# A change to a kernel

A Trainium2 kernel in Tile for eight cores. Each change is traced through the code before it is run; then its result is given, and at the end why.

## The inputs

From the reference program:

~~~python
kernel_name = 'mk_adaln_d1_jaxref_r8_2682d9'
_drawn_inputs = setup_float32
def setup_float32(seed: int=0):
    np.random.seed(seed)
    _w = jnp.asarray
    def _L0_attn_setup():
        import jax, jax.numpy as jnp
        import numpy as np
        DIM_IN, DIM_K, DIM_V, NH = (128, 128, 128, 16)
        DK, DV = (DIM_K // NH, DIM_V // NH)
        key = jax.random.key(0)
        kx, kq, kk, kv = jax.random.split(key, 4)
        x = jax.random.normal(kx, (4, 256, DIM_IN), dtype=jnp.float32)
        Wq = jax.random.normal(kq, (DIM_K, DIM_IN), dtype=jnp.float32) / np.sqrt(DIM_IN)
        Wk = jax.random.normal(kk, (DK, DIM_IN), dtype=jnp.float32) / np.sqrt(DIM_IN)
        Wv = jax.random.normal(kv, (DV, DIM_IN), dtype=jnp.float32) / np.sqrt(DIM_IN)
        return {'x': x, 'Wq': Wq, 'Wk': Wk, 'Wv': Wv}
    _L0_attn_in = _L0_attn_setup()
    def _L0_ffn_setup():
        import jax, jax.numpy as jnp
        import numpy as np
        TOP_K = 2
        key = jax.random.key(0)
        ks = jax.random.split(key, 6)
        B, T, H, E, F = (2, 256, 128, 8, 512)
        s = 0.02
        return {'hidden_states': jax.random.normal(ks[0], (B, T, H), dtype=jnp.float32), 'router_w': jax.random.normal(ks[1], (E, H), dtype=jnp.float32) * s, 'w1': jax.random.normal(ks[2], (E, F, H), dtype=jnp.float32) * s, 'b1': jax.random.normal(ks[3], (E, F), dtype=jnp.float32) * s, 'w2': jax.random.normal(ks[4], (E, H, F), dtype=jnp.float32) * s, 'b2': jax.random.normal(ks[5], (E, H), dtype=jnp.float32) * s}
    _L0_ffn_in = _L0_ffn_setup()
    _L0_c = _w((lambda *s: np.random.randn(*s).astype(np.float32) * 0.05)(8, 128))
    _L0_wmod = _w((lambda *s: np.random.randn(*s).astype(np.float32) * 0.05)(128, 6 * 128) * 128 ** (-0.5))
    _d = {'L0_attn_x': _L0_attn_in['x'], 'L0_attn_Wq': _L0_attn_in['Wq'], 'L0_attn_Wk': _L0_attn_in['Wk'], 'L0_attn_Wv': _L0_attn_in['Wv'], 'L0_ffn_router_w': _L0_ffn_in['router_w'], 'L0_ffn_w1': _L0_ffn_in['w1'], 'L0_ffn_b1': _L0_ffn_in['b1'], 'L0_ffn_w2': _L0_ffn_in['w2'], 'L0_ffn_b2': _L0_ffn_in['b2'], 'L0_c': _L0_c, 'L0_wmod': _L0_wmod}
    _x0 = _d['L0_attn_x']
    _d['L0_attn_x'] = jax.random.normal(jax.random.fold_in(jax.random.key(0), 1), (8, 512, 128), dtype=_x0.dtype)
    del _x0
    return _d
def setup_float32(seed=0):
    import zlib
    import numpy as np
    out = dict(_drawn_inputs(seed))
    spreads = {}
    factors = {'L0_ffn_router_w': 6.366,
     'L0_ffn_w1': 6.052,
     'L0_ffn_b1': 8.0,
     'L0_ffn_w2': 5.951,
     'L0_ffn_b2': 8.0}
    for name, (base, spread) in spreads.items():
        noise = np.random.default_rng([zlib.crc32(name.encode()), seed]).standard_normal(out[name].shape)
        drawn = base * np.exp(spread * noise) if base else spread * noise
        out[name] = jnp.asarray(drawn.astype(out[name].dtype))
    for name, factor in factors.items():
        out[name] = (out[name] * factor).astype(out[name].dtype)
    return out
def setup_inputs():
    return {k: jnp.asarray(v).astype(jnp.bfloat16) for k, v in setup_float32(0).items()}
~~~

## The kernel

This version passes the check below.

~~~python
import dataclasses
from contextlib import ExitStack
from concourse import mybir
import concourse.bass as bass
from concourse.masks import make_identity
from concourse.replica_groups import get_cc_xor_peer_info
AF = mybir.ActivationFunctionType
ALU = mybir.AluOpType
BF = mybir.dt.bfloat16
F32 = mybir.dt.float32
I32 = mybir.dt.int32
U32 = mybir.dt.uint32
SCALE = 8.0 ** -0.5
EPS = 1e-5
BOUND = 70.0
GU = 6
def input_shard_spec():
    cores = ("core_a", "core_b", "hbm")
    return {"L0_attn_x": (cores, None, None), "L0_c": (cores, None)}
def kernel(tc, ins, outs):
    nc = tc.nc
    out = outs[0]
    with (
        tc.tile_pool(name="const", bufs=1) as cp,
        tc.tile_pool(name="work", bufs=1) as wp,
        tc.tile_pool(name="pp", bufs=6) as pp,
        tc.tile_pool(name="dp", bufs=1, space=bass.MemoryType.DRAM) as dp,
        tc.tile_pool(name="ps_av", bufs=1, space=bass.MemoryType.PSUM) as ps_av,
        tc.tile_pool(name="ps_mm", bufs=1, space=bass.MemoryType.PSUM) as ps_mm,
    ):
        def mm_tile():
            return ps_mm.tile([128, 512], F32, name="mm")
        def av_tile():
            return ps_av.tile([128, 512], F32, name="av")
        sc_stack = ExitStack()
        ps_sc = sc_stack.enter_context(tc.tile_pool(name="ps_sc", bufs=3, space=bass.MemoryType.PSUM))
        def sc_tile():
            return ps_sc.tile([128, 1024], F32, name="sc")
        def body(stack):
            nc.scalar.preload_act_table_set("natural_log_exp_and_others")
            xt = cp.tile([128, 4, 128], BF, name="xt")
            x_d = ins["L0_attn_x"][0]
            nc.sync.dma_start(out=xt[:, 0:2, :], in_=x_d[0:256, :].rearrange("(p t) d -> p t d", t=2))
            c_col = cp.tile([128, 1], BF, name="c_col")
            nc.sync.dma_start(out=c_col[:], in_=ins["L0_c"][0:1, :].rearrange("o p -> p o"))
            wmod = cp.tile([128, 768], BF, name="wmod")
            nc.sync.dma_start(out=wmod[:], in_=ins["L0_wmod"][:, :])
            nc.sync.dma_start(out=xt[:, 2:4, :], in_=x_d[256:512, :].rearrange("(t p) d -> p t d", t=2))
            wk = cp.tile([8, 128], BF, name="wk")
            nc.sync.dma_start(out=wk[:], in_=ins["L0_attn_Wk"][:, :])
            wq = cp.tile([128, 128], BF, name="wq")
            nc.sync.dma_start(out=wq[:], in_=ins["L0_attn_Wq"][:, :])
            wv = cp.tile([8, 128], BF, name="wv")
            nc.sync.dma_start(out=wv[:], in_=ins["L0_attn_Wv"][:, :])
            rw = cp.tile([8, 128], BF, name="rw")
            nc.sync.dma_start(out=rw[:], in_=ins["L0_ffn_router_w"][:, :])
            b2n = cp.tile([8, 128], BF, name="b2n")
            nc.sync.dma_start(out=b2n[:], in_=ins["L0_ffn_b2"][:, :])
            w1t0 = cp.tile([128, 8, 512], BF, name="w1t0")
            w2t0 = cp.tile([128, 4, 8, 128], BF, name="w2t0")
            b1z = cp.tile([128, 8, 512], BF, name="b1z")
            ident = cp.tile([128, 128], BF, name="ident")
            make_identity(nc, ident[:])
            wqT = cp.tile([128, 152], BF, name="wqT")
            nc.gpsimd.memset(wqT[:, 128:152], 0.0)
            wkT = cp.tile([128, 128], BF, name="wkT")
            nc.gpsimd.memset(wkT[:], 0.0)
            vz = cp.tile([128, 4, 48], BF, name="vz")
            nc.gpsimd.memset(vz[:], 0.0)
            nc.gpsimd.memset(vz[:, :, 24:25], 1.0)
            epsc = cp.tile([128, 1], F32, name="epsc")
            nc.gpsimd.memset(epsc[:], EPS)
            identf = cp.tile([128, 128], F32, name="identf")
            nc.gpsimd.tensor_copy(identf[:], ident[:])
            mhalf = cp.tile([128, 2], F32, name="mhalf")
            nc.gpsimd.memset(mhalf[:], -0.5)
            iot = cp.tile([128, 8], F32, name="iot")
            nc.gpsimd.iota(iot[:], pattern=[[1, 8]], base=0, channel_multiplier=0, allow_small_or_imprecise_dtypes=True)
            pidx = cp.tile([128, 1], I32, name="pidx")
            nc.gpsimd.iota(pidx[:], pattern=[[1, 1]], base=0, channel_multiplier=1)
            econ = cp.tile([128, 128], F32, name="econ")
            nc.gpsimd.affine_select(econ[:], identf[:], pattern=[[0, 128]], compare_op=ALU.not_equal, fill=-1.0, base=-127, channel_multiplier=1)
            nc.gpsimd.memset(econ[:, 127:128], 0.0)
            onesf = cp.tile([128, 128], F32, name="onesf")
            nc.gpsimd.memset(onesf[:], 1.0)
            xn2f = [wp.tile([128, 2, 128], F32, name=f"xn2f{h}") for h in range(2)]
            wb = [wp.tile([128, 2, 128], BF, name=f"wb{h}") for h in range(2)]
            for h in range(2):
                nc.gpsimd.memset(xn2f[h][:, :, 127:128], 1.0)
                nc.gpsimd.memset(wb[h][:], 0.0)
            ones16 = cp.tile([128, 17], F32, name="ones16")
            nc.gpsimd.memset(ones16[:], 1.0)
            nc.gpsimd.affine_select(ones16[:, 0:16], ones16[:, 0:16], pattern=[[-8, 16]], compare_op=ALU.is_ge, fill=0.0, base=0, channel_multiplier=1)
            nc.gpsimd.affine_select(ones16[:, 0:16], ones16[:, 0:16], pattern=[[8, 16]], compare_op=ALU.is_ge, fill=0.0, base=7, channel_multiplier=-1)
            b2r = cp.tile([128, 128], BF, name="b2r")
            nc.gpsimd.memset(b2r[:], 0.0)
            nc.gpsimd.memset(b1z[:].rearrange("p e f -> p (e f)").bitcast(F32), 0.0)
            w1r = ins["L0_ffn_w1"].rearrange("e f z -> (e f) z")
            w1o = w1t0[:].rearrange("p e f -> p (e f)").unsqueeze(1)
            for i in range(2):
                nc.sync.dma_start_transpose(out=w1o[:, :, 2048 * i:2048 * i + 2048], in_=w1r[2048 * i:2048 * i + 2048, :])
            w2r = ins["L0_ffn_w2"].rearrange("e h f -> (e h) f")
            w2o = w2t0[:].rearrange("p t e h -> p t (e h)")
            for i in range(2):
                nc.sync.dma_start_transpose(out=w2o[:, :, 512 * i:512 * i + 512], in_=w2r[512 * i:512 * i + 512, :])
            nc.sync.dma_start(out=b1z[127:128, :, :], in_=ins["L0_ffn_b1"].rearrange("(o e) f -> o e f", o=1))
            wg16 = cp.tile([128, 2, 128], BF, name="wg16")
            for a in range(2):
                base = wmod[:, 256 + 16 * a:256 + 16 * a + 128]
                nc.gpsimd.tensor_copy(
                    wg16[:, a, :].rearrange("p (g h d) -> p g h d", g=4, h=2),
                    dataclasses.replace(base, ap=[base.ap[0], [32, 4], [8, 2], [1, 16]]))
            mv = wp.tile([128, 4, 2], F32, name="mv1")
            rs1 = wp.tile([128, 4], F32, name="rs1")
            lnv = wp.tile([128, 4], F32, name="lnv")
            xn = wp.tile([128, 4, 128], BF, name="xn")
            hT = wp.tile([128, 512], BF, name="hT")
            kT = wp.tile([128, 512], BF, name="kT")
            qT = [wp.tile([128, 512], BF, name=f"qT{j}") for j in range(4)]
            def stats(t):
                st = wp.tile([128, 6], F32, name=f"st1{t}")
                nc.vector.bn_stats(st[:], xt[:, t, :])
                return st
            def rstd(a):
                s = slice(2 * a, 2 * a + 2)
                nc.scalar.activation(lnv[:, s], mv[:, s, 1], AF.Ln, bias=epsc[:])
                nc.scalar.activation(rs1[:, s], lnv[:, s], AF.Exp, scale=-0.5)
            def norm(t):
                nc.vector.tensor_scalar(xn[:, t, :], xt[:, t, :], mv[:, t, 0:1], rs1[:, t:t + 1], op0=ALU.subtract, op1=ALU.mult)
            def spin(o, n):
                nc.tensor.matmul(o[:, 0:n], lhsT=warm[:, 0:128], rhs=warm[:, 0:n], start=True, stop=True)
            def proj(o, w, half):
                nc.tensor.matmul(o, lhsT=w, rhs=hT[:, 256 * half:256 * half + 256], start=True, stop=True)
            def wqv(j):
                return wqT[:, 8 * j:8 * j + 128]
            with tc.manual_schedule(engines={mybir.EngineType.DVE}):
                warm = cp.tile([128, 512], BF, name="warm")
                nc.vector.memset(warm[:], 0.0)
                pj = sc_tile()
                for i in range(14):
                    spin(pj[:], 256)
                st = [stats(t) for t in range(2)]
                nc_ = wp.tile([128, 1], F32, name="nc_")
                nc.vector.tensor_scalar(nc_[:], c_col[:], -1.0, 80.0, op0=ALU.mult, op1=ALU.min)
                for t in range(2):
                    nc.vector.bn_aggr(mv[:, t, :], st[t][:])
                ec = wp.tile([128, 1], F32, name="ec")
                nc.scalar.activation(ec[:], nc_[:], AF.Exp)
                rstd(0)
                ec1 = wp.tile([128, 1], F32, name="ec1")
                nc.vector.tensor_scalar(ec1[:], ec[:], 1.0, None, op0=ALU.add)
                rc = wp.tile([128, 1], F32, name="rc")
                nc.vector.reciprocal(rc[:], ec1[:])
                sc = wp.tile([128, 1], BF, name="sc")
                nc.vector.tensor_tensor(sc[:], rc[:], c_col[:], op=ALU.mult)
                for t in range(2):
                    norm(t)
                pm, pw = mm_tile(), av_tile()
                pwb = pw[:].bitcast(BF)
                for i in range(2):
                    nc.tensor.matmul(pm[:, i:i + 1], lhsT=wmod[:, 128 * i:128 * i + 128], rhs=sc[:], start=True, stop=True)
                sa = cp.tile([128, 1], F32, name="sa")
                ca1 = cp.tile([128, 1], F32, name="ca1")
                nc.vector.tensor_scalar(ca1[:], pm[:, 1:2], 1.0, None, op0=ALU.add)
                nc.vector.tensor_copy(sa[:], pm[:, 0:1])
                pt = [sc_tile(), sc_tile()]
                def xpose(a):
                    ptb = pt[a][:].bitcast(BF)
                    for k in range(2):
                        nc.tensor.transpose(ptb[:, 128 * k:128 * k + 128], xn[:, 2 * a + k, :], ident[:])
                def modul(a):
                    ptb = pt[a][:].bitcast(BF)
                    nc.vector.tensor_scalar(hT[:, 256 * a:256 * a + 256], ptb[:, 0:256], ca1[:], sa[:], op0=ALU.mult, op1=ALU.add)
                spin(pt[0][:], 256)
                xpose(0)
                nc.tensor.transpose(pwb[:, 128:136], wk[:], ident[0:8, 0:8])
                nc.tensor.transpose(pwb[:, 0:128], wq[:], ident[:])
                nc.scalar.copy(
                    wkT[:].rearrange("p (g d) -> p g d", g=4)[:, :, 0:8],
                    pwb[:, 128:136].unsqueeze(1).to_broadcast([128, 4, 8]),
                )
                nc.scalar.copy(wqT[:, 0:128], pwb[:, 0:128])
                st = [stats(t) for t in (2, 3)]
                modul(0)
                for t in range(2):
                    nc.vector.bn_aggr(mv[:, 2 + t, :], st[t][:])
                rstd(1)
                pk, pq = mm_tile(), av_tile()
                for i in range(2):
                    spin(pt[1][:], 256)
                proj(pk[:, 0:256], wkT[:], 0)
                proj(pq[:, 0:256], wqv(0), 0)
                for i in range(4):
                    spin(pt[1][:], 256)
                nc.vector.tensor_copy(kT[:, 0:256], pk[:, 0:256])
                nc.scalar.copy(qT[0][:, 0:256], pq[:, 0:256])
                for t in range(2):
                    norm(2 + t)
            pexp = {}
            def scores(u, into=None):
                half, j, ktp = u // 8, (u % 8) // 2, u % 2
                tl = [sc_tile(), sc_tile()]
                for k in range(2):
                    kt = 2 * ktp + k
                    for g in range(4):
                        gp, gi = divmod(g, 2)
                        nc.tensor.matmul(
                            tl[gp][:, 512 * gi + 256 * k:512 * gi + 256 * k + 256],
                            lhsT=kT[32 * g:32 * g + 32, 128 * kt:128 * kt + 128],
                            rhs=qT[j][32 * g:32 * g + 32, 256 * half:256 * half + 256],
                            start=True, stop=True,
                        )
                ps = []
                for gp in range(2):
                    p = into[gp] if into else pp.tile([128, 1024], BF, name="p")
                    nc.scalar.activation(p[:], tl[gp][:], AF.Exp, scale=SCALE)
                    ps.append(p)
                pexp[u] = ps
            def av(u, pav):
                j, ktp = (u % 8) // 2, u % 2
                a, hh = divmod(j, 2)
                ps = pexp.pop(u)
                for k in range(2):
                    kt = 2 * ktp + k
                    for g in range(4):
                        gp, gi = divmod(g, 2)
                        nc.tensor.matmul(
                            pav[32 * g:32 * g + 32, 256 * a:256 * a + 256],
                            lhsT=vz[:, kt, 16 - 16 * hh:48 - 16 * hh],
                            rhs=ps[gp][:, 512 * gi + 256 * k:512 * gi + 256 * k + 256],
                            start=(hh == 0 and kt == 0), stop=(hh == 1 and kt == 3),
                            skip_group_check=True,
                            tile_position=(0, 32 * g),
                        )
            def t_flag():
                ab = wp.tile([128, 2], F32, name="ab")
                sq = wp.tile([128, 2], F32, name="sq")
                for i, t in enumerate((qT[0], kT)):
                    nc.vector.tensor_reduce(ab[:, i:i + 1], t[:], axis=mybir.AxisListType.X, op=ALU.max, apply_absolute_value=True)
                nc.vector.tensor_tensor(sq[:], ab[:], ab[:], op=ALU.mult)
                p = mm_tile()
                spin(p, 512)
                nc.tensor.matmul(p[0:1, 0:16], lhsT=sq[:, 0:1], rhs=ones16[:, 0:16], start=True, stop=True)
                nc.tensor.matmul(p[0:1, 16:17], lhsT=sq[:, 1:2], rhs=ones16[:, 16:17], start=True, stop=True)
                qk = wp.tile([1, 2], F32, name="qk")
                nc.vector.tensor_reduce(qk[:, 0:1], p[0:1, 0:16], axis=mybir.AxisListType.X, op=ALU.max)
                nc.vector.tensor_scalar(qk[:, 1:2], p[0:1, 16:17], 0.25, qk[:, 0:1], op0=ALU.mult, op1=ALU.mult)
                unsafe = wp.tile([1, 1], I32, name="unsafe")
                nc.vector.tensor_scalar(unsafe[:], qk[:, 1:2], (BOUND / SCALE) ** 2, 0.0, op0=ALU.is_le, op1=ALU.is_equal)
                engs = [mybir.EngineType.PE, mybir.EngineType.Activation, mybir.EngineType.DVE]
                return nc.values_load(unsafe[0:1, 0:1], engines=engs, min_val=0, max_val=1)
            def true_max():
                pm5 = wp.tile([128, 1], I32, name="pm5")
                nc.vector.tensor_scalar(pm5[:], pidx[:], 31, None, op0=ALU.bitwise_and)
                low = wp.tile([128, 1], F32, name="low")
                nc.vector.tensor_scalar(low[:], pm5[:], 8, None, op0=ALU.is_lt)
                one8 = wp.tile([128, 1], F32, name="one8")
                nc.vector.tensor_scalar(one8[:], pm5[:], 8, None, op0=ALU.is_equal)
                nm = wp.tile([128, 128], BF, name="nm")
                nc.vector.memset(nm[:], 0.0)
                for j in range(4):
                    for t in range(4):
                        for gp in range(2):
                            s_ = sc_tile()
                            for gi in range(2):
                                r = slice(64 * gp + 32 * gi, 64 * gp + 32 * gi + 32)
                                nc.tensor.matmul(s_[:, 512 * gi:512 * gi + 512], lhsT=qT[j][r, 128 * t:128 * t + 128], rhs=kT[r, :], start=True, stop=True)
                            rm = wp.tile([128, 2], F32, name="rm")
                            nc.vector.tensor_reduce(rm[:], s_[:].rearrange("p (a b) -> p a b", a=2), axis=mybir.AxisListType.X, op=ALU.max)
                            for gi in range(2):
                                c_ = 64 * gp + 32 * gi + 8
                                nc.vector.tensor_scalar(nm[:, c_:c_ + 1], rm[:, gi:gi + 1], -1.0, None, op0=ALU.mult)
                        pt_ = mm_tile()
                        ptb = pt_[:].bitcast(BF)[:, 0:128]
                        nc.tensor.transpose(ptb, nm[:], ident[:])
                        q_ = qT[j][:, 128 * t:128 * t + 128]
                        nc.vector.scalar_tensor_tensor(q_, q_, low[:], ptb, op0=ALU.mult, op1=ALU.add)
                nc.vector.tensor_scalar(kT[:], kT[:], one8[:], None, op0=ALU.add)
            def guard(flag, u, pav):
                with tc.If(flag > 0):
                    true_max()
                    for i in range(u + 2):
                        if i < u:
                            scores(i)
                            av(i, pav)
                        else:
                            scores(i, pexp[i])
            gate16 = cp.tile([128, 2], F32, name="gate16")
            gbc = cp.tile([128, 1], F32, name="gbc")
            cb1 = cp.tile([128, 1], F32, name="cb1")
            sb_ = cp.tile([128, 1], F32, name="sb_")
            qb = cp.tile([128, 128], BF, name="qb")
            qf = cp.tile([128, 128], F32, name="qf")
            dgb = cp.tile([128, 128], F32, name="dgb")
            gbB = cp.tile([128, 128], F32, name="gbB")
            rwT = cp.tile([128, 8], F32, name="rwT")
            rwQ = cp.tile([128, 8], F32, name="rwQ")
            w1T = cp.tile([128, 8, 512], BF, name="w1T")
            w2T = cp.tile([128, 8, 4, 128], BF, name="w2T")
            def t_k1q1():
                p = mm_tile()
                proj(p[:, 0:256], wkT[:], 1)
                pw2 = av_tile()
                nc.tensor.transpose(pw2[:].bitcast(BF)[:, 0:8], wv[:], ident[0:8, 0:8])
                proj(pw2[:, 256:512], wqv(1), 0)
                nc.vector.tensor_copy(kT[:, 256:512], p[:, 0:256])
                nc.vector.tensor_copy(wvT[:], pw2[:].bitcast(BF)[:, 0:8])
                nc.vector.tensor_copy(qT[1][:, 0:256], pw2[:, 256:512])
            wvT = cp.tile([128, 8], BF, name="wvT")
            def t_vq2():
                p = mm_tile()
                spin(p, 256)
                spin(p, 256)
                for kt in range(4):
                    nc.tensor.matmul(p[:, 8 * kt:8 * kt + 8], lhsT=hT[:, 128 * kt:128 * kt + 128], rhs=wvT[:], start=True, stop=True)
                proj(p[:, 256:512], wqv(2), 0)
                nc.vector.tensor_copy(vz[:, :, 16:24], p[:, 0:32].rearrange("p (k d) -> p k d", k=4))
                nc.vector.tensor_copy(qT[2][:, 0:256], p[:, 256:512])
            def t_q3mod():
                p = mm_tile()
                spin(p, 512)
                spin(p, 256)
                proj(p[:, 0:256], wqv(3), 0)
                pb = p[:].bitcast(BF)
                nc.tensor.transpose(pb[:, 512:520], rw[:], ident[0:8, 0:8])
                for a in range(2):
                    nc.tensor.matmul(p[:, 384 + a:385 + a], lhsT=wg16[:, a, :], rhs=sc[:], start=True, stop=True)
                for o, i in ((2, 5), (3, 3), (4, 4)):
                    nc.tensor.matmul(p[:, 384 + o:385 + o], lhsT=wmod[:, 128 * i:128 * i + 128], rhs=sc[:], start=True, stop=True)
                nc.vector.tensor_copy(qT[3][:, 0:256], p[:, 0:256])
                nc.vector.tensor_copy(rwT[:], pb[:, 512:520])
                p = p[:, 384:389]
                md = wp.tile([128, 5], F32, name="md")
                nc.vector.tensor_copy(md[:], p[:, 0:5])
                nc.vector.tensor_scalar(cb1[:], md[:, 4:5], 1.0, None, op0=ALU.add)
                g3 = md[:, 0:3]
                sgn = wp.tile([128, 3], F32, name="sgn")
                nc.vector.tensor_scalar(sgn[:], g3, 0.0, 2.0, op0=ALU.is_ge, op1=ALU.mult)
                ngm = wp.tile([128, 3], F32, name="ngm")
                nc.vector.tensor_scalar(ngm[:], g3, -1.0, 0.25, op0=ALU.mult, op1=ALU.max)
                mag = wp.tile([128, 3], F32, name="mag")
                nc.vector.tensor_tensor(mag[:], g3, ngm[:], op=ALU.max)
                gt = wp.tile([128, 3], F32, name="gt")
                nc.vector.scalar_tensor_tensor(gt[:], sgn[:], -1.0, mag[:], op0=ALU.add, op1=ALU.mult)
                pm8 = wp.tile([128, 1], I32, name="pm8")
                nc.vector.tensor_scalar(pm8[:], pidx[:], 8, None, op0=ALU.bitwise_and)
                msk = wp.tile([128, 1], F32, name="msk")
                nc.vector.tensor_scalar(msk[:], pm8[:], 0, None, op0=ALU.is_equal)
                gm = wp.tile([128, 2], F32, name="gm")
                nc.vector.tensor_scalar(gm[:], gt[:, 0:2], 1.0, msk[:], op0=ALU.subtract, op1=ALU.mult)
                nc.vector.tensor_scalar(gate16[:], gm[:], 1.0, None, op0=ALU.add)
                nc.vector.tensor_copy(gbc[:], gt[:, 2:3])
                nc.vector.tensor_copy(sb_[:], md[:, 3:4])
                nc.vector.tensor_scalar(qf[:], econ[:], cb1[:], None, op0=ALU.mult)
                nc.vector.tensor_copy(qf[:, 127:128], sb_[:])
                nc.vector.tensor_copy(qb[:], qf[:])
                nc.vector.tensor_scalar(dgb[:], identf[:], gbc[:], None, op0=ALU.mult)
            def t_q4(j):
                p = mm_tile()
                spin(p, 512)
                proj(p[:, 0:256], wqv(j), 1)
                proj(p[:, 256:512], wqv(j + 1), 1)
                nc.vector.tensor_copy(qT[j][:, 256:512], p[:, 0:256])
                nc.vector.tensor_copy(qT[j + 1][:, 256:512], p[:, 256:512])
            def t_gbrw():
                p = mm_tile()
                spin(p, 256)
                nc.tensor.matmul(p[:, 0:128], lhsT=onesf[:], rhs=dgb[:], start=True, stop=True)
                nc.tensor.matmul(p[:, 128:136], lhsT=qf[:], rhs=rwT[:], start=True, stop=True)
                nc.vector.tensor_copy(gbB[:], p[:, 0:128])
                nc.vector.tensor_copy(rwQ[:], p[:, 128:136])
                nc.vector.tensor_tensor(b2r[0:8, :], b2n[:], gbB[0:8, :], op=ALU.mult)
            def t_w2(e):
                nc.gpsimd.tensor_tensor(
                    w2T[:, e, :, :], w2t0[:, :, e, :],
                    gbB[:].unsqueeze(1).to_broadcast([128, 4, 128]), op=ALU.mult)
            def t_w1(e, p=None, c0=0, c1=512, o=0):
                if p is None:
                    p = mm_tile()[:]
                    spin(p, 512)
                nc.tensor.matmul(p[:, o:o + c1 - c0], lhsT=qb[:], rhs=w1t0[:, e, c0:c1], start=True, stop=True)
                return lambda: nc.vector.tensor_tensor(w1T[:, e, c0:c1], p[:, o:o + c1 - c0], b1z[:, e, c0:c1], op=ALU.add)
            accS = [wp.tile([128, 2, 256], BF, name=f"accS{h}") for h in range(2)]
            x1 = [wp.tile([128, 2, 128], F32, name=f"x1{h}") for h in range(2)]
            xTb = [wp.tile([128, 256], BF, name=f"xTb{h}") for h in range(2)]
            xTf = [wp.tile([128, 256], F32, name=f"xTf{h}") for h in range(2)]
            acc = [wp.tile([128, 2, 128], F32, name=f"acc{h}") for h in range(2)]
            wts = [wp.tile([128, 2, 8], F32, name=f"wts{h}") for h in range(2)]
            def post_evac(h, pav, a):
                nc.vector.tensor_scalar(accS[h][:, a, :], pav[:, 256 * a:256 * a + 256], gate16[:, a:a + 1], None, op0=ALU.mult)
            def post1(h, pt):
                pb = pt.bitcast(BF)[:, 0:512]
                pv = pb.rearrange("p (t g a q) -> p t g a q", t=2, g=4, a=2)
                for t in range(2):
                    for a in range(2):
                        nc.tensor.transpose(pv[:, t, :, a, :], accS[h][:, a, 128 * t:128 * t + 128], ident[:])
                ph = pb.rearrange("p (s q) -> p s q", q=16)
                rec = wp.tile([128, 32], F32, name=f"rec{h}")
                nc.vector.reciprocal(rec[:].unsqueeze(2), ph[:, :, 8:9])
                at = wp.tile([128, 32, 8], F32, name=f"at{h}")
                nc.vector.tensor_tensor(at[:], ph[:, :, 0:8], rec[:].unsqueeze(2).to_broadcast([128, 32, 8]), op=ALU.mult)
                nc.vector.tensor_tensor(
                    x1[h][:].rearrange("p a b -> p (a b)"), at[:].rearrange("p a b -> p (a b)"),
                    xt[:, 2 * h:2 * h + 2, :].rearrange("p a b -> p (a b)"), op=ALU.add)
                mv2 = wp.tile([128, 2, 2], F32, name=f"mv2{h}")
                for t in range(2):
                    st = wp.tile([128, 6], F32, name=f"st2{h}{t}")
                    nc.vector.bn_stats(st[:], x1[h][:, t, :])
                    nc.vector.bn_aggr(mv2[:, t, :], st[:])
                ve = wp.tile([128, 2], F32, name=f"ve{h}")
                nc.vector.tensor_scalar(ve[:], mv2[:, :, 1], EPS, None, op0=ALU.add)
                rs = wp.tile([128, 2], F32, name=f"rs2{h}")
                nc.gpsimd.tensor_tensor(rs[:], ve[:], mhalf[:], op=ALU.pow)
                for t in range(2):
                    nc.vector.tensor_scalar(xn2f[h][:, t, 0:127], x1[h][:, t, 0:127], mv2[:, t, 0:1], rs[:, t:t + 1], op0=ALU.subtract, op1=ALU.mult)
            def post2(h, pt):
                for t in range(2):
                    nc.tensor.transpose(pt[:, 128 * t:128 * t + 128], xn2f[h][:, t, :], identf[:])
                nc.vector.tensor_copy(xTb[h][:], pt[:, 0:256])
                nc.vector.tensor_copy(xTf[h][:], pt[:, 0:256])
            def post3(h, pt, use_exp):
                for t in range(2):
                    nc.tensor.matmul(pt[:, 8 * t:8 * t + 8], lhsT=xTf[h][:, 128 * t:128 * t + 128], rhs=rwQ[:], start=True, stop=True)
                lg = pt[:, 0:16].rearrange("p (a b) -> p a b", a=2)
                mx = wp.tile([128, 2, 8], F32, name=f"mx{h}")
                ix = wp.tile([128, 2, 8], U32, name=f"ix{h}")
                for t in range(2):
                    nc.vector.max_with_indices(mx[:, t, :], ix[:, t, :], lg[:, t, :])
                df = wp.tile([128, 2], F32, name=f"df{h}")
                nc.vector.tensor_tensor(df[:].unsqueeze(2), mx[:, :, 1:2], mx[:, :, 0:1], op=ALU.subtract)
                ixf = wp.tile([128, 2, 8], F32, name=f"ixf{h}")
                nc.vector.tensor_copy(ixf[:].rearrange("p a b -> p (a b)"), ix[:].rearrange("p a b -> p (a b)"))
                w01 = wp.tile([128, 2, 2], F32, name=f"w01{h}")
                tw = wp.tile([128, 2], F32, name=f"tw{h}")
                if use_exp:
                    nc.scalar.activation(tw[:], df[:], AF.Exp)
                    e1 = wp.tile([128, 2], F32, name=f"e1{h}")
                    nc.vector.tensor_scalar(e1[:], tw[:], 1.0, None, op0=ALU.add)
                    nc.vector.reciprocal(w01[:, :, 0], e1[:])
                    nc.vector.tensor_tensor(w01[:, :, 1], w01[:, :, 0], tw[:], op=ALU.mult)
                else:
                    nc.scalar.activation(tw[:], df[:], AF.Tanh, scale=0.5)
                    nc.vector.tensor_scalar(w01[:, :, 0], tw[:], -0.5, 0.5, op0=ALU.mult, op1=ALU.add)
                    nc.vector.tensor_scalar(w01[:, :, 1], tw[:], 0.5, 0.5, op0=ALU.mult, op1=ALU.add)
                ws = []
                for k in range(2):
                    eq = wp.tile([128, 2, 8], F32, name=f"eq{h}_{k}")
                    nc.vector.tensor_tensor(
                        eq[:], iot[:].unsqueeze(1).to_broadcast([128, 2, 8]),
                        ixf[:, :, k:k + 1].to_broadcast([128, 2, 8]), op=ALU.is_equal)
                    wk = wp.tile([128, 2, 8], F32, name=f"wk{h}_{k}")
                    nc.vector.tensor_tensor(wk[:], eq[:], w01[:, :, k:k + 1].to_broadcast([128, 2, 8]), op=ALU.mult)
                    ws.append(wk)
                nc.vector.tensor_tensor(wts[h][:], ws[0][:], ws[1][:], op=ALU.add)
                nc.vector.tensor_copy(wb[h][:, :, 0:8], wts[h][:])
            wbT = [wp.tile([128, 256], BF, name=f"wbT{h}") for h in range(2)]
            def post4(h, pt):
                ptb = pt.bitcast(BF)
                for t in range(2):
                    nc.tensor.transpose(ptb[:, 128 * t:128 * t + 128], wb[h][:, t, :], ident[:])
                nc.vector.tensor_copy(wbT[h][:], ptb[:, 0:256])
            def post5(h, pt):
                for t in range(2):
                    nc.tensor.matmul(pt[:, 128 * t:128 * t + 128], lhsT=wbT[h][:, 128 * t:128 * t + 128], rhs=b2r[:], start=True, stop=True)
                if h == 0:
                    nc.vector.tensor_tensor(acc[h][:].rearrange("p a b -> p (a b)"), pt[:, 0:256], x1[h][:].rearrange("p a b -> p (a b)"), op=ALU.add)
                else:
                    nc.vector.tensor_tensor(acc[h][:, 0, :], pt[:, 0:128], acc[h][:, 0, :], op=ALU.add)
                    nc.vector.tensor_tensor(acc[h][:, 1, :], pt[:, 128:256], x1[h][:, 1, :], op=ALU.add)
            pavs = {}
            def spun(n):
                p = mm_tile()
                for i in range(n):
                    spin(p, 512)
                return p[:]
            def do_w1(e):
                t_w1(e)()
            def with_w1(n, half, f):
                p = spun(n)
                ev = t_w1(7, p, 256 * half, 256 * half + 256, 256)
                f(p)
                ev()
            misc = {
                1: [t_q3mod],
                2: [lambda: t_q4(0)],
                3: [lambda: t_q4(2)],
                4: [t_gbrw, lambda: flags.append(t_flag())],
                5: [lambda: open_cc(), lambda: do_w1(0)],
                6: [lambda: do_w1(1)],
                7: [lambda: do_w1(2)],
                8: [lambda: post_evac(0, pavs[0], 0), lambda: post_evac(0, pavs[0], 1), lambda: do_w1(3)],
                9: [lambda: post1(0, spun(2))],
                10: [lambda: do_w1(4)],
                11: [lambda: do_w1(5)],
                12: [lambda: post2(0, spun(1))],
                13: [lambda: with_w1(1, 0, lambda p: post3(0, p, True))],
                14: [lambda: do_w1(6)],
                15: [lambda: with_w1(1, 1, lambda p: post4(0, p))],
            }
            for e in range(8):
                misc[5 + e].append(lambda e=e: t_w2(e))
            parts = [(0, 2), (2, 3), (3, 4)]
            ev = [cp.tile([128, 8, 256], BF, name="ev0")]
            ev += [dp.tile([8, 128, 128], BF, name=f"ev{k}") for k in (1, 2)]
            nc.gpsimd.memset(ev[0][:].rearrange("p a b -> p (a b)").bitcast(F32), 0.0)
            for k in (1, 2):
                nc.sync.dma_start(out=ev[k][:].flatten().rearrange("(p x) -> p x", p=128), in_=ev[0][:].rearrange("p a b -> p (a b)")[:, 0:1024])
            ccs = []
            def open_cc():
                ccs.append(stack.enter_context(tc.collective(replica_groups=[list(range(8))], shared_outs=[e_[:] for e_ in ev], sems=3)))
            def deliver(i):
                cc = ccs[0]
                lo, hi = parts[i]
                for arm in tc.SwitchCoreId([mybir.EngineType.Pool], n=128):
                    r = arm.logical % 8
                    base = arm.logical - r
                    if r == 0:
                        if i == 0:
                            cc.wait_entry_barrier(synchronizes=[e_[:] for e_ in ev])
                        tot = 0
                        for s in range(1, 8):
                            tot += bin(get_cc_xor_peer_info(base + s, s).peer_dma_mask).count("1")
                        cc.wait_inc(cc.sems[i], tot, acquire=[ev[i][:]])
                    else:
                        peer = get_cc_xor_peer_info(arm.logical, r)
                        cc.remote_dma(
                            ev[0][:, r, :] if i == 0 else ev[i][r, :, :], outb[:, lo:hi, :].rearrange("p a b -> p (a b)"),
                            remote_sem=cc.sems[i], pid=peer.peer_pid, routing_id=peer.peer_routing_id, dma_engine_mask=peer.peer_dma_mask)
                if i == 0:
                    o = out[:, 0:256, :].rearrange("r (p t) d -> p r (t d)", t=2)
                    nc.sync.dma_start(out=o[:, 0, :], in_=outb[:, 0:2, :].rearrange("p t d -> p (t d)"))
                    nc.sync.dma_start(out=o[:, 1:8, :], in_=ev[0][:, 1:8, :])
                else:
                    rows = slice(128 + 128 * i, 256 + 128 * i)
                    nc.sync.dma_start(out=out[0, rows, :], in_=outb[:, lo, :])
                    nc.sync.dma_start(out=out[1:8, rows, :], in_=ev[i][1:8, :, :])
            flags = []
            scores(0)
            xpose(1)
            modul(1)
            t_k1q1()
            for u in range(16):
                if u + 1 < 16:
                    scores(u + 1)
                if u == 0:
                    t_vq2()
                if u >= 1:
                    h = (u - 1) // 8
                    if h not in pavs:
                        pavs[h] = av_tile()[:]
                    av(u - 1, pavs[h])
                for f in misc.get(u, []):
                    f()
                if u == GU:
                    guard(flags[0], u, pavs[0])
            nc.scalar.preload_act_table_set("gelu_and_others")
            sc_stack.close()
            ps_h = stack.enter_context(tc.tile_pool(name="ps_h", bufs=6, space=bass.MemoryType.PSUM, reuse_waits="tile"))
            def h_tile():
                return ps_h.tile([128, 512], F32, name="h")
            outb = cp.tile([128, 4, 128], BF, name="outb")
            aseq = [(0, 0, 2, e, 2 * k, 2) for e in range(8) for k in range(2)]
            aseq += [(1, t, t + 1, e, 0, 4) for t in range(2) for e in range(8)]
            bseq = [(0, 0, 2, e) for e in range(8)] + [(1, t, t + 1, e) for t in range(2) for e in range(8)]
            ges = {}
            nb = [0]
            def moe_a(h, lo, hi, e, f0, nf):
                n = 128 * (hi - lo)
                ph = h_tile()
                for k in range(nf):
                    ft = f0 + k
                    nc.tensor.matmul(ph[:, n * k:n * k + n], lhsT=w1T[:, e, 128 * ft:128 * ft + 128], rhs=xTb[h][:, 128 * lo:128 * hi], start=True, stop=True)
                g_ = pp.tile([128, 512], BF, name="g", bufs=8)
                nc.scalar.activation(g_[:], ph[:], AF.Gelu)
                for k in range(nf):
                    for t in range(lo, hi):
                        ges[(h, t, e, f0 + k)] = g_[:, n * k + 128 * (t - lo):n * k + 128 * (t - lo) + 128]
            def moe_b(h, lo, hi, e):
                po = ((mm_tile, av_tile, h_tile)[nb[0] % (2 if h == 0 else 3)]())[:]
                nb[0] += 1
                for t in range(lo, hi):
                    for ft in range(4):
                        nc.tensor.matmul(po[:, 128 * t:128 * t + 128], lhsT=ges.pop((h, t, e, ft)), rhs=w2T[:, e, ft, :], start=(ft == 0), stop=(ft == 3))
                for t in range(lo, hi):
                    dst = outb[:, 2 * h + t, :] if e == 7 else acc[h][:, t, :]
                    src = x1 if (h, t, e) == (1, 0, 0) else acc
                    nc.vector.scalar_tensor_tensor(dst, po[:, 128 * t:128 * t + 128], wts[h][:, t, e:e + 1], src[h][:, t, :], op0=ALU.mult, op1=ALU.add)
            ai = [0]
            def upto(n):
                while ai[0] <= n and ai[0] < len(aseq):
                    moe_a(*aseq[ai[0]])
                    ai[0] += 1
            av(15, pavs[1])
            post_evac(1, pavs[1], 0)
            post_evac(1, pavs[1], 1)
            upto(2)
            post5(0, h_tile()[:])
            upto(3)
            post1(1, h_tile()[:])
            upto(4)
            before = {
                4: [lambda: post2(1, h_tile()[:])],
                5: [lambda: post3(1, h_tile()[:], False)],
                9: [lambda: post4(1, h_tile()[:])],
                11: [lambda: post5(1, h_tile()[:])],
            }
            for i, bs in enumerate(bseq):
                upto(2 * i + 4 if i < 8 else i + 10)
                for f in before.get(i, []):
                    f()
                moe_b(*bs)
                if i in (7, 15, 23):
                    deliver((i - 7) // 8)
        with ExitStack() as stack, tc.manual_schedule(engines={mybir.EngineType.PE, mybir.EngineType.Activation, mybir.EngineType.Pool}):
            body(stack)
~~~

## The check

Each version is built for the chip and then run in the instruction-level simulator with its race detector on. The run must end, and the outputs must be finite and agree with the reference within bounds. A version can fail by a data race, a semaphore race, a deadlock, NaN or inf, wrong values, a read of memory that it has not written, or a refusal by the build. The simulator fills memory that was never written with NaN and refuses most reads of bytes that still belong to an earlier tile. Tile gives a tile its slot at its first write; tiles of one tag take their slots in the order in which the code first writes them, while other ready work may be reordered; a deadlock over slots is found when the kernel is built.

## Change 1, to the kernel above

~~~diff
--- before.py
+++ after.py
@@ -13,7 +13,7 @@
 SCALE = 8.0 ** -0.5
 EPS = 1e-5
 BOUND = 70.0
-GU = 6
+GU = 9
 def input_shard_spec():
     cores = ("core_a", "core_b", "hbm")
     return {"L0_attn_x": (cores, None, None), "L0_c": (cores, None)}
@@ -88,7 +88,7 @@
             for h in range(2):
                 nc.gpsimd.memset(xn2f[h][:, :, 127:128], 1.0)
                 nc.gpsimd.memset(wb[h][:], 0.0)
-            ones16 = cp.tile([128, 17], F32, name="ones16")
+            ones16 = cp.tile([128, 32], BF, name="ones16")
             nc.gpsimd.memset(ones16[:], 1.0)
             nc.gpsimd.affine_select(ones16[:, 0:16], ones16[:, 0:16], pattern=[[-8, 16]], compare_op=ALU.is_ge, fill=0.0, base=0, channel_multiplier=1)
             nc.gpsimd.affine_select(ones16[:, 0:16], ones16[:, 0:16], pattern=[[8, 16]], compare_op=ALU.is_ge, fill=0.0, base=7, channel_multiplier=-1)
@@ -232,21 +232,25 @@
                             skip_group_check=True,
                             tile_position=(0, 32 * g),
                         )
+            sqs = [wp.tile([128, 512], BF, name=f"sq{i}") for i in range(2)]
+            nmx = wp.tile([16, 2], F32, name="nmx")
+            def t_square():
+                for i, t in enumerate((qT[0], kT)):
+                    nc.gpsimd.tensor_tensor(sqs[i][:], t[:], t[:], op=ALU.mult)
+            def t_norms(i):
+                p = mm_tile()
+                nc.tensor.matmul(p[0:16, :], lhsT=ones16[:, 16 * i:16 * i + 16], rhs=sqs[i][:], start=True, stop=True)
+                nc.vector.tensor_reduce(nmx[:, i:i + 1], p[0:16, :], axis=mybir.AxisListType.X, op=ALU.max)
             def t_flag():
-                ab = wp.tile([128, 2], F32, name="ab")
-                sq = wp.tile([128, 2], F32, name="sq")
-                for i, t in enumerate((qT[0], kT)):
-                    nc.vector.tensor_reduce(ab[:, i:i + 1], t[:], axis=mybir.AxisListType.X, op=ALU.max, apply_absolute_value=True)
-                nc.vector.tensor_tensor(sq[:], ab[:], ab[:], op=ALU.mult)
+                qk = wp.tile([16, 1], F32, name="qk")
+                nc.vector.tensor_tensor(qk[:], nmx[:, 0:1], nmx[:, 1:2], op=ALU.mult)
                 p = mm_tile()
                 spin(p, 512)
-                nc.tensor.matmul(p[0:1, 0:16], lhsT=sq[:, 0:1], rhs=ones16[:, 0:16], start=True, stop=True)
-                nc.tensor.matmul(p[0:1, 16:17], lhsT=sq[:, 1:2], rhs=ones16[:, 16:17], start=True, stop=True)
-                qk = wp.tile([1, 2], F32, name="qk")
-                nc.vector.tensor_reduce(qk[:, 0:1], p[0:1, 0:16], axis=mybir.AxisListType.X, op=ALU.max)
-                nc.vector.tensor_scalar(qk[:, 1:2], p[0:1, 16:17], 0.25, qk[:, 0:1], op0=ALU.mult, op1=ALU.mult)
+                nc.tensor.matmul(p[0:1, 0:16], lhsT=qk[:], rhs=identf[0:16, 0:16], start=True, stop=True)
+                top = wp.tile([1, 1], F32, name="top")
+                nc.vector.tensor_reduce(top[:], p[0:1, 0:16], axis=mybir.AxisListType.X, op=ALU.max)
                 unsafe = wp.tile([1, 1], I32, name="unsafe")
-                nc.vector.tensor_scalar(unsafe[:], qk[:, 1:2], (BOUND / SCALE) ** 2, 0.0, op0=ALU.is_le, op1=ALU.is_equal)
+                nc.vector.tensor_scalar(unsafe[:], top[:], 4.0 * (BOUND / SCALE) ** 2, 0.0, op0=ALU.is_le, op1=ALU.is_equal)
                 engs = [mybir.EngineType.PE, mybir.EngineType.Activation, mybir.EngineType.DVE]
                 return nc.values_load(unsafe[0:1, 0:1], engines=engs, min_val=0, max_val=1)
             def true_max():
@@ -483,11 +487,11 @@
             misc = {
                 1: [t_q3mod],
                 2: [lambda: t_q4(0)],
-                3: [lambda: t_q4(2)],
-                4: [t_gbrw, lambda: flags.append(t_flag())],
-                5: [lambda: open_cc(), lambda: do_w1(0)],
-                6: [lambda: do_w1(1)],
-                7: [lambda: do_w1(2)],
+                3: [lambda: t_q4(2), lambda: t_square()],
+                4: [t_gbrw],
+                5: [lambda: open_cc(), lambda: do_w1(0), lambda: t_norms(0)],
+                6: [lambda: do_w1(1), lambda: t_norms(1)],
+                7: [lambda: do_w1(2), lambda: flags.append(t_flag())],
                 8: [lambda: post_evac(0, pavs[0], 0), lambda: post_evac(0, pavs[0], 1), lambda: do_w1(3)],
                 9: [lambda: post1(0, spun(2))],
                 10: [lambda: do_w1(4)],
~~~

### Trace

1. The hunks, in diff order.
- `GU = 6` becomes `GU = 9`. This moves the `guard(flags[0], u, pavs[0])` call from trip 6 to trip 9. It touches the `av` tag in PSUM (`bufs=1`), the `sc` tag (3), the `p` tag (6) and the `mm` tag (1).
- `ones16` goes from [128, 17] F32 to [128, 32] BF. The two `affine_select` calls still act on columns 0:16.
- New tiles are `sqs` (2 of [128, 512] BF) and `nmx` ([16, 2] F32). New functions are `t_square` (Pool) and `t_norms` (PE and DVE, `mm` tag). `t_flag` is rewritten with `qk` [16, 1] and `top` [1, 1].
- `misc` is reordered: `t_square` at trip 3, `t_norms(0)` at 5, `t_norms(1)` at 6, `t_flag` at 7.

2. `ones16` and the head sums. After the memset and the two selects, column c in 0..15 keeps 1 where 8c <= p <= 8c+7, so it sums one head's eight rows of `qT[0]` squared. Columns 16..31 remain 1 everywhere. `t_norms(1)` takes `ones16[:, 16:32]`, so each of 16 output rows holds the sum of `kT` squared over all 128 partitions. `wkT` fills 8 columns in each of four groups of 32, so this is four times the squared key norm. The new threshold `4.0 * (BOUND / SCALE) ** 2` carries that factor, where the old code had 0.25. Does the product line up per head? `nmx` row c holds head c's maximum and four times the key maximum; `qk` multiplies them. The arithmetic agrees.

3. Are the new operands legal? `t_square` reads `qT[0]` and `kT` and writes `sqs`, all in SBUF, so Pool never meets PSUM. `t_norms` is a bf16 by bf16 matmul, K=128, M=16, N=512, output 512 fp32 = 2048 bytes = one bank. `t_flag` multiplies `qk` (K=16, M=1) by `identf[0:16, 0:16]`, both F32 starting at partition 0, with output [1, 16]. `tensor_tensor` on `nmx` has both SBUF inputs in quadrant 0. `tensor_reduce` reads a single PSUM input. Nothing is refused on these lines.

4. Who writes before the first reads? `qT[0][:, 0:256]` comes from the prologue's `nc.scalar.copy`. `qT[0][:, 256:512]` comes from `t_q4(0)` at trip 2. `kT` halves come from the prologue and from `t_k1q1` before the loop. `t_square` runs at trip 3, after all four. `sqs` precedes `t_norms` (trips 5 and 6), both columns of `nmx` precede `t_flag` (trip 7), and `flags[0]` is appended at trip 7, before trip 9 reads it. The true branch later overwrites `qT` and `kT`, but those reads by `t_square` come earlier in code and Tile's dependency tracking covers them. Closed.

5. `mm` slots. `mm_tile` has one buffer, and each added use (`t_norms`, then `t_flag`) is written and read to the end before the next `mm_tile()` is written. Trip 5: `do_w1(0)` evacuates in `t_w1(e)()`, then `t_norms(0)` writes and reduces. No tile remains needed across a later one. Space in SBUF grows by about 2 KiB against a total well below the limit.

6. The loop and the moved guard, first in the old position. At u = 6: `h = (6 - 1) // 8 = 0`, so `av(5, pavs[0])` is the latest accumulation. `guard` replays `i` = 0..5 with `av(i, pavs[0])`, then rewrites `pexp[6]` and `pexp[7]`. The remaining `av(6)` and `av(7)` go to `pavs[0]` at trips 7 and 8. `pavs[0]` is still the live tile of the tag.

7. Now at u = 9. `scores(10)` is issued first. Then `h = (9 - 1) // 8 = 1`; 1 is not in `pavs`, so `pavs[h] = av_tile()[:]` makes a second tile with tag `av`, and `av(8, pavs[1])` writes it: 8 matmuls on PE. Then `misc[9]` runs `post1`. Only after that does `if u == GU: guard(flags[0], u, pavs[0])` run. Inside `guard`, `for i in range(11)` calls `av(i, pav)` for `i` = 0..8 with `pav` = `pavs[0]`. So the instruction stream holds, in this order: writes to `pavs[0]` (trips 1 to 8), the reads in `post_evac` (trip 8), writes to `pavs[1]` (trip 9), and then writes to `pavs[0]` again within the `If`.

8. Can `pavs[1]` get a slot? `ps_av` is opened with `bufs=1`, and both tiles come from `av_tile` under `name="av"`. The slot of `pavs[0]` is released after every accessor of `pavs[0]`, including the matmuls inside `tc.If(flag > 0)`. A flag value of 0 at run time does not remove them, because the block is traced when the kernel is built. Thus the first write of `pavs[1]` waits for the release, and the release waits for the guard's PE instructions.

9. Could the scheduler move the guard ahead of `av(8, pavs[1])`? The kernel runs under `tc.manual_schedule(engines={mybir.EngineType.PE, ...})`, so PE issues in code order: the `av(8, pavs[1])` matmuls stand before the guard's block. PE would hold at the first of them for a slot that only later PE instructions could free. The cycle is closed, and no other buffer of the tag exists: `pq`, `pw` and `pw2` are earlier tiles of the same slot.

10. Is another outcome possible first? Were the slot handed over without regard to the later accessors, the guard would write bytes belonging to `pavs[1]`. The release rule, by which a release depends on all accessors, excludes that. Independent of slots, the replay would also be logically wrong on the true branch: `post_evac(0, ...)` at trip 8 has already taken `pavs[0]` into `accS[0]`, and `i` = 8 belongs to half 1 yet goes into the half 0 tile. That branch matters only when the flag is set, and it comes after the slot cycle.

11. The other tags in the guard. At u = 9, `pexp` holds units 9 and 10, i.e. four live `p` tiles out of six; each replayed unit takes the other two and returns them in `av`. `sc` tiles cycle as at trip 6. `pexp[9]` and `pexp[10]` exist for `scores(i, pexp[i])`. These places hold up, so the fault is confined to the `av` tag.

12. Weighing. The flag computation, its types and its bounds stand. The certain fault is the late use of `pavs[0]` after `pavs[1]` has been first written with one `av` buffer and PE in fixed order: it does not depend on data or timing. The wrong replay comes second and needs the flag. The forecast is a deadlock over the `av` slot, found while the kernel is built.

Verdict before the run: it deadlocks (chance of passing: 4 in 100).

### Result

The version deadlocked.

~~~text
concourse.bass_interp.DeadlockException: Deadlock detected!
Tile av_664 (needed by I-665, InstMatmult from kernel.py::227) is waiting for a slot of tag 'av' (without tag= or offset=, a tile's tag is its name) of pool 'ps_av' (bufs=1); all of that tag's slots are held by av_378.
If the tiles on a line above must be live at the same time, raise bufs= for their tag or give some of them another tag.
Core 0, ins I-666, InstMatmult from kernel.py::227 deadlocked waiting for instruction I-665, InstMatmult from kernel.py::227 to start in instruction I-666
Core 0, ins I-667, InstMatmult from kernel.py::227 deadlocked waiting for instruction I-666, InstMatmult from kernel.py::227 to start in instruction I-667
Core 0, ins I-669, InstMatmult from kernel.py::227 deadlocked waiting for instruction I-668, InstMatmult from kernels/tile_own_f
~~~

## Trying a fix

Steps 7 to 9 found this: av_664, needed by I-665 at kernel.py::227, is the trip 9 `pavs[1]`; av_378 is `pavs[0]`, kept by the guard. The guard must follow `av(7, ...)` and, by step 10, precede `post_evac`: trip 8, ahead of `misc`.

~~~diff
--- before.py
+++ after.py
@@ -14,5 +14,5 @@
 EPS = 1e-5
 BOUND = 70.0
-GU = 9
+GU = 8
 def input_shard_spec():
     cores = ("core_a", "core_b", "hbm")
@@ -554,8 +554,8 @@
                         pavs[h] = av_tile()[:]
                     av(u - 1, pavs[h])
+                if u == GU:
+                    guard(flags[0], u, pavs[0])
                 for f in misc.get(u, []):
                     f()
-                if u == GU:
-                    guard(flags[0], u, pavs[0])
             nc.scalar.preload_act_table_set("gelu_and_others")
             sc_stack.close()
~~~

The last access to `pavs[0]` becomes `post_evac` in trip 8, before `pavs[1]` is written. `flags[0]` exists from trip 7. The replay covers units 0 to 7, all of half 0, and rewrites `pexp[8]` and `pexp[9]`: four live `p` tiles plus two replayed make six, the limit. Space is unchanged. What remains is a fault in the new bf16 `ones16` or norm lines that the deadlock hid; a pass is likely. Chance of passing: 88 in 100.

The patched version passed the check.

The pass confirms that the slot cycle is gone, which cures the fault. It does not show the true branch's values, and the patched version was not run on a chip. "must follow `av(7, ...)`" is false: `GU = 6` guarded before it, and by the code `GU = 7` alone would serve, untested here. Given up is the guard's delay past `misc[8]` and the whole of trip 9. The changed flag code stays.

## Why change 1 failed

The deciding rule is the slot wait that the message states, with the order taken from the code: with one `av` buffer and PE in code order, no tile of the tag may be first written while a later PE instruction still uses the previous one.

At `GU = 6` the guard stood before the last two accumulations of half 0 and before `post_evac`, so every use of `pavs[0]` came before trip 9.

On a chip. The build stops while the instructions are being ordered, so no program exists and nothing reaches a chip.

The trace in hindsight. Steps 7 to 9 decided it. The recounts hold: 8 matmuls per `av` call, units 0..8 replayed, `pexp` 9 and 10 with four of six `p` tiles, and 2 KiB per partition for `sqs`. Step 5's "well below the limit" is asserted without a sum; the patched version keeps those tiles, which settles it. The same pass settles steps 2 and 3 as far as the simulator's run exercises them, and step 4 too, because `t_square`, `t_norms` and `t_flag` stay at the same trips.

Step 10's second fault, replay after `post_evac` and unit 8 put into the half 0 tile, is absent from the patched version: its guard at trip 8 replays units 0..7 before `post_evac`. The true branch's wrong values in the failing version were not run.

To carry over. When a block that reads or writes a pool's tile is moved later, check whether other tiles of the same tag are first written in between. If one of them needs the slot that the moved use still holds (with `bufs=1`, the first of them does), and engine order or a dependence keeps that use behind the first write, the kernel locks, even where the use is inside an `If` that would not be taken.
